# A change to a kernel

A Trainium2 kernel in raw Bass. Each change is traced through the code before it is run; then its result is given, and at the end why.

## The inputs

From the reference program:

~~~python
kernel_name = 'mk_conv_preact_d2_conv_nchw256_r2_5adcac'
_drawn_inputs = setup_inputs
def setup_inputs(seed: int=0):
    np.random.seed(seed)
    _w = jnp.asarray
    def _rec_inputs():
        import jax
        import jax.numpy as jnp
        _gk = jax.random.key(seed)
        x = -0.0003929 + 0.9999 * jax.random.normal(jax.random.fold_in(_gk, 1), (16, 128, 32, 32), jnp.float32)
        return x
    x = _rec_inputs()
    def _L0_conv_setup():
        import jax, jax.numpy as jnp
        import numpy as np
        from jax import lax
        BN_EPS = 1e-05
        key = jax.random.key(seed)
        ks = jax.random.split(key, 4)
        B, C1, H, W = (16, 128, 32, 32)
        E, C2, K = (4, 128, 3)
        x = jax.random.normal(ks[0], (B, C1, H, W), dtype=jnp.float32)
        w_route = jax.random.normal(ks[1], (E, C1), dtype=jnp.float32) * 0.02
        b_route = jnp.zeros((E,), dtype=jnp.float32)
        w_experts = jax.random.normal(ks[2], (E, C2, C1, K, K), dtype=jnp.float32) * 0.02
        bn_gamma = jnp.ones((C2,), dtype=jnp.float32)
        bn_beta = jnp.zeros((C2,), dtype=jnp.float32)
        bn_mean = jnp.zeros((C2,), dtype=jnp.float32)
        bn_var = jnp.ones((C2,), dtype=jnp.float32)
        return {'x': x, 'w_route': w_route, 'b_route': b_route, 'w_experts': w_experts, 'bn_gamma': bn_gamma, 'bn_beta': bn_beta, 'bn_mean': bn_mean, 'bn_var': bn_var}
    _L0_conv_all = _L0_conv_setup()
    _L0_conv_in = {k: v for k, v in _L0_conv_all.items() if k in ('w_route', 'b_route', 'w_experts', 'bn_gamma', 'bn_beta', 'bn_mean', 'bn_var')}
    del _L0_conv_all
    def _L1_conv_setup():
        import jax, jax.numpy as jnp
        import numpy as np
        key = jax.random.key(seed)
        kx, kw = jax.random.split(key)
        x = jax.random.normal(kx, (32, 128, 56, 56), dtype=jnp.float32)
        W = jax.random.normal(kw, (128, 128, 3, 3), dtype=jnp.float32)
        return {'x': x, 'W': W}
    _L1_conv_all = _L1_conv_setup()
    _L1_conv_in = {k: v for k, v in _L1_conv_all.items() if k in ('W',)}
    del _L1_conv_all
    return {'x': x, 'L0_conv_w_route': _L0_conv_in['w_route'], 'L0_conv_b_route': _L0_conv_in['b_route'], 'L0_conv_w_experts': _L0_conv_in['w_experts'], 'L0_conv_bn_gamma': _L0_conv_in['bn_gamma'], 'L0_conv_bn_beta': _L0_conv_in['bn_beta'], 'L0_conv_bn_mean': _L0_conv_in['bn_mean'], 'L0_conv_bn_var': _L0_conv_in['bn_var'], 'L1_conv_W': _L1_conv_in['W']}
def setup_inputs(seed=0):
    import zlib
    import numpy as np
    out = dict(_drawn_inputs(seed))
    spreads = {'L0_conv_b_route': (0.0, 0.381),
     'L0_conv_bn_gamma': (1.0, 0.2),
     'L0_conv_bn_beta': (0.0, 0.1),
     'L0_conv_bn_mean': (0.0, 0.1),
     'L0_conv_bn_var': (1.0, 0.2)}
    factors = {'L0_conv_w_route': 52.774}
    for name, (base, spread) in spreads.items():
        noise = np.random.default_rng([zlib.crc32(name.encode()), seed]).standard_normal(out[name].shape)
        drawn = base * np.exp(spread * noise) if base else spread * noise
        out[name] = jnp.asarray(drawn.astype(out[name].dtype))
    for name, factor in factors.items():
        out[name] = (out[name] * factor).astype(out[name].dtype)
    return out
~~~

## The kernel

This version passes the check below. Parts that the changes do not touch are left out, as marked.

~~~python
from contextlib import ExitStack
import numpy as np
import concourse.bass as bass
from concourse import mybir
F32 = mybir.dt.float32
F16 = mybir.dt.float16
I32 = mybir.dt.int32
ALU = mybir.AluOpType
ACT = mybir.ActivationFunctionType
B, C, H, W = 16, 128, 32, 32
E, K = 4, 3
HW = H * W
GSIZE = 4
PH = H + 2
KCO = K * C
BANK = 512
GN_EPS = 1e-5
BN_EPS = 1e-5
ACT_SCALE = 256.0
ROOT_HW = 32.0
TILES, TROWS = H // 4, 4
POINTS = 6
M1, M2, P1, P2, P0, PINF = range(POINTS)
INVERSE_SCALE = -1.0 / 6.0
# ... lines 25 to 42 stand in the diff
            return ctx.enter_context(nc.sbuf_tensor(name, shape, dt))
        def psum(name, shape):
            return ctx.enter_context(nc.psum_tensor(name, shape, F32))
        def sem(name):
# ... lines 47 to 56 stand in the diff
        minus = sb("minus", [C, BANK])
        sums = sb("sums", [C, TILES, 2, W])
        diffs = sb("diffs", [C, TILES, 2, W])
# ... lines 60 to 65 left out
        ws_raw = sb("ws_raw", [C, K * KCO])
        ws = sb("ws", [C, K * KCO], F16)
        prm = sb("prm", [C, P_COLS])
# ... lines 69 to 77 stand in the diff
        bn_mscale = sb("bn_mscale", [C, 1])
        bn_shift = sb("bn_shift", [C, 1])
        bn_direct = sb("bn_direct", [C, 1])
# ... lines 81 to 93 stand in the diff
        ysum = sb("ysum", [C, B])
        zr = sb("zr", [C, B])
        pooled = sb("pooled", [C, B, E])
        th = sb("th", [C, B, E])
        route = sb("route", [C, B, E])
        pb = psum("pb", [C, TILES, 2, W])
        pa = psum("pa", [C, TILES, 2, W])
        pe_ = psum("pe_", [C, TILES, 2, W])
# ... lines 102 to 109 stand in the diff
        zeroed = sem("zeroed")
        gdist_ready = sem("gdist_ready")
        gge_ready = sem("gge_ready")
        gmat_ready = sem("gmat_ready")
        bn_ve_ready = sem("bn_ve_ready")
        bn_rs_ready = sem("bn_rs_ready")
# ... lines 116 to 133 stand in the diff
        th_ready = sem("th_ready")
        route_ready = sem("route_ready")
        xn_ready = sem("xn_ready")
        mix_first = sem("mix_first")
        mixed = sem("mixed")
# ... lines 139 to 142 left out
        v_ready = sem("v_ready")
        direct_ready = sem("direct_ready")
        m_ready = sem("m_ready")
# ... lines 146 to 161 left out
        ND = 1
# ... lines 163 to 168 stand in the diff
            return ap.rearrange("p t k w -> p (t k w)")
        def wait(eng, s, n):
            if n > 0:
                eng.wait_ge(s, n)
# ... lines 173 to 181 stand in the diff
            return (IN if c < LAG else MID), (2 if c < B else 1)
        def small_bank(c):
            return pc[:, c - 1, :] if c in (1, 2) else ps[:]
        def gnm(c, a, b):
            return small_bank(c)[:, 2 * c + a:2 * c + b]
        def gvar(c, a, b):
            return small_bank(c)[:, 64 + 2 * c + a:64 + 2 * c + b]
# ... lines 189 to 194 left out
        def wait_h(eng, i):
            if i == B - 1:
                eng.wait_ge(h_ready, h_before(i) + 2)
            elif i in DVE_RESIDUAL:
                eng.wait_ge(h_ready, h_before(i) + 1)
            else:
# ... lines 201 to 207 stand in the diff
                return ((BANK, BANK + BANK // 2), (0, BANK), (BANK + BANK // 2, HW))
            return ((0, BANK), (BANK, HW))
# ... lines 210 to 218 left out
        def _(sp):
            def load(i):
# ... lines 221 to 228 stand in the diff
            load_row(G0, 0)
            load_row(G2, 2)
            load(2)
            load(3)
            sp.dma_start(ws_raw[:], ws_v).then_inc(ws_loaded, 16)
            for i in range(4, B):
                sp.wait_ge(x_loaded[i - 3], 16)
# ... lines 236 to 249 left out
        def _(pool):
            g = nc.gpsimd
            def power(c):
                a, b = cols(c)
                pool.wait_ge(ve_ready, c + 1)
                g.tensor_tensor(rstd[:, c, a:b], ve[:, c, a:b], nhalf[:, a:b], ALU.pow).then_inc(rstd_ready, 1)
            def residual(i):
                pool.wait_ge(silu_ready, silus(i))
                g.dma_start(img(i), flat3(y[i % 2][:]), accum_op=ALU.add).then_inc(added[i % 2], 16)
            def add_output(i):
                pool.wait_ge(h_stored[i], 16)
                pool.wait_ge(evacuated, i + 1)
# ... lines 262 to 270 stand in the diff
            g.tensor_tensor(bn_rs[:], bn_ve[:], nhalf[:, 0:1], ALU.pow).then_inc(bn_rs_ready, 1)
            for c in range(LAG):
# ... lines 273 to 283 left out
        def _(pe):
# ... lines 285 to 288 left out
            def group_means(c):
                a, b = cols(c)
                if b > IN:
                    pe.wait_ge(nm_in_ready, c + 1)
# ... lines 293 to 328 stand in the diff
                    c0, c1 = reach(kx, 0, W, W)
                    mm = mm_(bank[:, :, j, c0:c1], weights[:, kx * C:(kx + 1) * C],
                             V[t % 2][:, :, k, c0 + kx - 1:c1 + kx - 1], start=(n == 0), stop=(n == K - 1))
                return mm
# ... lines 333 to 340 left out
            def plus_points(t):
# ... lines 342 to 344 left out
                for j, k in enumerate((P1, P2)):
                    pe.wait_ge(kernel_ready, 4 * r + k + 1)
                    mm = point(t, pa, j, k, UM[t % 2][:, k, :])
                mm.then_inc(m_ready, 1)
            def end_points(t):
                r = rank(t)
# ... lines 351 to 357 stand in the diff
                r0, r1 = reach(ky, first // W, last // W, H)
                c0, c1 = reach(kx, 0, W, W)
                rows = conv_psum(first, last).rearrange("p (h w) -> p h w", w=W)
                mm = mm_(rows[:, r0 - first // W:r1 - first // W, c0:c1], ws[:, tap * C:(tap + 1) * C],
# ... lines 362 to 372 left out
            def sign_conv_last():
                i = B - 1
                one, two, three = out_parts(i)
                for part, (first, last) in ((0, two), (0, one), (1, one), (1, two), (0, three), (1, three)):
# ... lines 377 to 384 left out
                    if part == 0 and (first, last) == three:
                        pe.wait_ge(sums_ready, 2 * (B - ND))
                    for tap in TAP_ORDER:
                        product(i, part, tap, first, last)
            pe.wait_ge(zeroed, 2)
            warm(WARM[0])
# ... lines 391 to 423 stand in the diff
                    sign_conv_last()
# ... lines 425 to 437 stand in the diff
            activation = nc.scalar.activation
            def mean_in(i):
                act.wait_ge(x_loaded[i], 16)
                wait(act, nm_in_ready, i)
                activation(junk["mean"][:], img(i), ACT.Identity, scale=-1.0 / (HW * ROOT_HW),
                           accum_out=nm[:, i, IN:IN + 1]).then_inc(nm_in_ready, 1)
            def var_in(i):
                act.wait_ge(nm_in_ready, i + 1)
                wait(act, var_in_ready, i)
                activation(junk["var"][:], img(i), ACT.Square, bias=nm[:, i, IN:IN + 1], scale=1.0 / ROOT_HW,
                           accum_out=var[:, i, IN:IN + 1]).then_inc(var_in_ready, 1)
# ... lines 449 to 453 left out
            def var_mid(i):
                c = i + LAG
                wait_h(act, i)
                act.wait_ge(nm_mid_ready, i + 1)
                wait(act, var_mid_ready, i)
                activation(junk["mid"][:], img(i), ACT.Square, bias=nm[:, c, MID:MID + 1], scale=1.0 / ROOT_HW,
                           accum_out=var[:, c, MID:MID + 1]).then_inc(var_mid_ready, 1)
# ... lines 461 to 478 stand in the diff
                act.wait_ge(logits_ready, i + 1)
                activation(th[:, i, :], logits(i), ACT.Tanh, scale=0.5).then_inc(th_ready, 1)
                act.wait_ge(th_ready, i + 1)
# ... lines 482 to 499 stand in the diff
            def copy_minus(t):
                r = rank(t)
                act.wait_ge(m_ready, 3 * r + 1)
                wait(act, sums_ready, 2 * r)
                activation(minus[:], flat3(pb[:]), ACT.Copy).then_inc(minus_ready, 1)
            def silu(i):
# ... lines 506 to 511 left out
                elif i < B - 1:
                    act.wait_ge(y_ready, 4 * (rank(i) + 1))
                    activation(flat3(y[i % 2][:]), flat3(y[i % 2][:]), ACT.Silu, bias=bn_shift[:, 0:1],
                               scale=bn_tiles[:, 0:1], accum_out=ysum[:, i:i + 1]).then_inc(silu_ready, 1)
                else:
                    for half in range(2):
                        act.wait_ge(y_ready, 4 * rank(i) + 4 + 2 * half)
                        part = flat3(y[i % 2][:, half * (TILES // 2):(half + 1) * (TILES // 2), :, :])
                        activation(part, part, ACT.Silu, bias=bn_shift[:, 0:1], scale=bn_tiles[:, 0:1]) \
# ... lines 521 to 527 stand in the diff
                    activation(hi[i % 2][:, first:last, :], img(i).rearrange("p (h w) -> p h w", h=H)[:, first:last, :],
                               ACT.Identity, bias=nbias[:, c, MID:MID + 1], scale=rstd[:, c, MID:MID + 1]) \
                        .then_inc(hi_ready, 1)
            def split_hn(i):
                c = i + LAG
                wait(act, lo_ready, i)
                activation(hn[:], img(i), ACT.Identity, bias=nbias[:, c, MID:MID + 1],
                           scale=rstd[:, c, MID:MID + 1]).then_inc(hn_ready, 1)
            def evacuate(i):
                act.wait_ge(conv_ready, 2 * (i + 1))
# ... lines 538 to 596 stand in the diff
        def _(dve):
# ... lines 598 to 616 stand in the diff
                v.tensor_tensor(bn_full[:], bn_rs[:], prm[:, P_GAMMA:P_GAMMA + 1], ALU.mult).then_inc(bn_ready, 1)
                dve.wait_ge(bn_ready, 1)
                v.tensor_tensor(bn_mscale[:], bn_full[:], prm[:, P_MEAN:P_MEAN + 1], ALU.mult).then_inc(bn_ready, 1)
                v.tensor_scalar(bn_direct[:], bn_full[:], 1.0 / ACT_SCALE, None, ALU.mult).then_inc(bn_ready, 1)
                v.tensor_scalar(bn_tiles[:], bn_full[:], INVERSE_SCALE / ACT_SCALE, None, ALU.mult) \
                 .then_inc(bn_ready, 1)
# ... lines 623 to 665 stand in the diff
                if e == 1:
# ... lines 667 to 678 stand in the diff
                                       op0=ALU.mult, op1=ALU.add).then_inc(even_ready, 1)
# ... lines 680 to 686 stand in the diff
                 .then_inc(kernel_ready, 1)
                dve.wait_ge(even_ready, 2 * r + 2)
                v.scalar_tensor_tensor(out=um[:, first + 1, :], in0=u[:, G1, :], scalar=2.0 * sign,
                                       in1=even[:, 1, :], op0=ALU.mult, op1=ALU.add).then_inc(kernel_ready, 1)
# ... lines 691 to 700 stand in the diff
            def transform(i):
                if i < ND or i >= B:
# ... lines 703 to 717 left out
            def inverse_sums(t):
                r = rank(t)
                dve.wait_ge(minus_ready, r + 1)
                dve.wait_ge(m_ready, 3 * r + 2)
                v.tensor_tensor(flat3(sums[:]), flat3(pa[:]), minus[:], ALU.add).then_inc(sums_ready, 1)
                v.tensor_tensor(flat3(diffs[:]), flat3(pa[:]), minus[:], ALU.subtract).then_inc(sums_ready, 1)
# ... lines 724 to 739 left out
            def inverse_outer(t):
                r, yt = rank(t), y[t % 2]
                dve.wait_ge(outer_ready, 2 * r + 2)
                dve.wait_ge(m_ready, 3 * r + 3)
                for a, b in ((0, TILES // 2), (TILES // 2, TILES)) if t == B - 1 else ((0, TILES),):
                    for k, row, scale in ((0, 0, K_ZERO), (1, 3, K_INF)):
                        v.scalar_tensor_tensor(out=yt[:, a:b, row, :], in0=pe_[:, a:b, k, :], scalar=scale,
                                               in1=outer[:, a:b, k, :], op0=ALU.mult, op1=ALU.add) \
                         .then_inc(y_ready, 1)
            def residual(i):
                dve.wait_ge(silu_ready, silus(i))
                v.tensor_tensor(img(i), flat3(y[i % 2][:]), img(i), ALU.add).then_inc(h_ready, 1)
            def residual_last():
                i = B - 1
                for half in range(2):
                    dve.wait_ge(silu_ready, i + 1 + half)
                    part = img(i)[:, half * BANK:(half + 1) * BANK]
                    rows = flat3(y[i % 2][:, half * (TILES // 2):(half + 1) * (TILES // 2), :, :])
# ... lines 758 to 764 stand in the diff
                dve.wait_ge(hi_ready, i + 1 + (i == B - 1))
                if i >= 2:
                    dve.wait_ge(conv_ready, 2 * (i - 1))
                v.tensor_tensor(flat(lo[i % 2][:]), hn[:], flat(hi[i % 2][:]), ALU.subtract).then_inc(lo_ready, 1)
            def output_part(i, n):
                first, last = out_parts(i)[n]
                dve.wait_ge(conv_ready, 2 * i + 1 + n)
                part = img(i)[:, first:last]
# ... lines 773 to 856 stand in the diff
    from concourse.bass_utils import run_bass_kernel_spmd
# ... lines 858 to 872 left out
~~~

## The check

Each version is built for the chip and then run in the instruction-level simulator with its race detector on. The run must end, and the outputs must be finite and agree with the reference within bounds. A version can fail by a data race, a semaphore race, a deadlock, NaN or inf, wrong values, a read of memory that it has not written, or a refusal by the build. The simulator fills memory that was never written with NaN and refuses most reads of bytes that still belong to an earlier tile.

## Change 1, to the kernel above

~~~diff
--- before.py
+++ after.py
@@ -25,18 +25,21 @@
 K_ZERO, K_INF = -1.5, -6.0
 G0, G2, G1 = 0, 1, 2
 KX_ORDER = (1, 0, 2)
+DIRECT_PARTS = ((G1, (1,)), (G1, (0, 2)), (G0, (0, 1, 2)), (G2, (0, 1, 2)))
 TAP_ORDER = (4, 3, 5, 1, 0, 2, 7, 6, 8)
 MID, IN = 0, 1
 LAG = 3
 CHAINS = B + LAG
 LATE = 2
-WARM = (9, 4)
+RING = 3
+QUARTERS = 4
+WARM = (7, 3)
 P_GAMMA, P_BETA, P_MEAN, P_VAR, P_WROUTE, P_BROUTE, P_COLS = 0, 1, 2, 3, 4, 8, 12
 def build(nc, x, w_experts, w_sign, params, out):
     x_v = x.rearrange("b c h w -> b c (h w)")
     out_v = out.rearrange("b c h w -> b c (h w)")
     we_v = w_experts.rearrange("p k e x o -> p k e (x o)")
-    x_halves = x.rearrange("b c (s h) w -> b s c (h w)", s=2)
+    x_quarters = x.rearrange("b c (s h) w -> b s c (h w)", s=QUARTERS)
     ws_v = w_sign.rearrange("p y x o -> p (y x o)")
     with ExitStack() as ctx:
         def sb(name, shape, dt=F32):
@@ -47,10 +50,10 @@
             return ctx.enter_context(nc.semaphore(name))
         X = sb("X", [C, B * HW])
         we = sb("we", [C, E, K, KCO])
-        U = [sb(f"U{p}", [C, K, KCO]) for p in range(2)]
+        U = [sb(f"U{p}", [C, K, KCO]) for p in range(RING)]
         UM = [sb(f"UM{p}", [C, 4, KCO]) for p in range(2)]
         even = sb("even", [C, 2, KCO])
-        xn = [sb(f"xn{p}", [C, PH, W]) for p in range(2)]
+        xn = [sb(f"xn{p}", [C, PH, W]) for p in range(RING)]
         e_rows = sb("e_rows", [C, TILES, TROWS, W])
         f_rows = sb("f_rows", [C, TILES, 2, W])
         V = [sb(f"V{p}", [C, TILES, POINTS, W]) for p in range(2)]
@@ -69,9 +72,10 @@
         ones = sb("ones", [C, C])
         gdist = sb("gdist", [C, C], I32)
         gge = sb("gge", [C, C])
+        gsum = sb("gsum", [C, C])
         gmat = sb("gmat", [C, C])
-        gmat_hw = sb("gmat_hw", [C, C])
         nhalf = sb("nhalf", [C, 2])
+        epsilon = sb("epsilon", [C, 1])
         bn_ve = sb("bn_ve", [C, 1])
         bn_rs = sb("bn_rs", [C, 1])
         bn_full = sb("bn_full", [C, 1])
@@ -81,13 +85,15 @@
         bn_tiles = sb("bn_tiles", [C, 1])
         bshare = sb("bshare", [C, E])
         wroute = sb("wroute", [C, E])
-        halves = {i: sb(f"halves{i}", [C, 2, 6]) for i in (0, 1, B - 1)}
+        parts = {i: sb(f"parts{i}", [C, n, 6]) for i, n in ((0, QUARTERS), (1, 2), (B - 1, 2))}
         agg = {i: sb(f"agg{i}", [C, 2]) for i in (0, 1, B - 1)}
         junk = {n: sb(f"junk_{n}", [C, HW]) for n in ("mean", "var", "mid")}
         warm_out = sb("warm_out", [C, 1])
         nm = sb("nm", [C, CHAINS, 2])
         var = sb("var", [C, CHAINS, 2])
+        dev = sb("dev", [C, B])
         dev2 = sb("dev2", [C, CHAINS, 2])
+        spread = sb("spread", [C, CHAINS, 2])
         ve = sb("ve", [C, CHAINS, 2])
         rstd = sb("rstd", [C, CHAINS, 2])
         nbias = sb("nbias", [C, CHAINS, 2])
@@ -102,8 +108,8 @@
         pc = psum("pc", [C, 2, BANK])
         pd = psum("pd", [C, 2, BANK])
         ps = psum("ps", [C, BANK])
-        x_half_loaded = sem("x_half_loaded")
-        x_loaded = [sem(f"x_loaded{i}") for i in range(B)]
+        x_quarter_loaded = [sem(f"x_quarter_loaded{q}") for q in range(QUARTERS)]
+        x_loaded = {i: sem(f"x_loaded{i}") for i in range(1, B)}
         we_loaded = [sem(f"we_loaded{g}") for g in range(K)]
         ws_loaded = sem("ws_loaded")
         prm_loaded = sem("prm_loaded")
@@ -116,18 +122,21 @@
         bn_ready = sem("bn_ready")
         route_prm_ready = sem("route_prm_ready")
         ws_ready = sem("ws_ready")
-        halves_ready = sem("halves_ready")
+        parts_ready = sem("parts_ready")
         agg_ready = sem("agg_ready")
         nm_in_ready = sem("nm_in_ready")
         nm_mid_ready = sem("nm_mid_ready")
         var_in_ready = sem("var_in_ready")
         var_mid_ready = sem("var_mid_ready")
         gnm_ready = sem("gnm_ready")
+        dev_ready = sem("dev_ready")
         dev2_ready = sem("dev2_ready")
+        spread_ready = sem("spread_ready")
         gvar_ready = sem("gvar_ready")
         ve_ready = sem("ve_ready")
         rstd_ready = sem("rstd_ready")
-        nbias_ready = sem("nbias_ready")
+        nbias_mid_ready = sem("nbias_mid_ready")
+        nbias_in_ready = sem("nbias_in_ready")
         zr_ready = sem("zr_ready")
         pooled_ready = sem("pooled_ready")
         logits_ready = sem("logits_ready")
@@ -163,6 +172,9 @@
         DVE_RESIDUAL = (0, B - 2, B - 1)
         def img(i):
             return X[:, i * HW:(i + 1) * HW]
+        def quarter(q):
+            n = HW // QUARTERS
+            return img(0)[:, q * n:(q + 1) * n]
         def flat(ap):
             return ap.rearrange("p a b -> p (a b)")
         def flat3(ap):
@@ -173,9 +185,13 @@
         def rank(t):
             return max(t - ND, 0)
         def mixes_before(t):
-            return K * (E - 1) * min(t, ND) + (E - 1) * rank(t)
+            return len(DIRECT_PARTS) * (E - 1) * min(t, ND) + (E - 1) * rank(t)
         def firsts_before(t):
-            return K * min(t, ND) + rank(t)
+            return len(DIRECT_PARTS) * min(t, ND) + rank(t)
+        def kernel_part(u, part):
+            g, taps = DIRECT_PARTS[part]
+            row = u[:, g, :].rearrange("p (k n) -> p k n", k=K)
+            return row[:, taps[0]:taps[-1] + 1:max(taps[-1] - taps[0], 2) if len(taps) == 2 else 1, :]
         def direct_bank(i):
             return (pc, pd)[i + 2 - ND]
         def cols(c):
@@ -201,7 +217,7 @@
                 eng.wait_ge(added[i % 2], 16 * (dma_added_before(i) + 1))
         def silus(i):
             return i + 1 + (i == B - 1)
-        def dev2s(c):
+        def columns_to(c):
             return sum(cols(k)[1] - cols(k)[0] for k in range(c + 1))
         def out_parts(i):
             if i == B - 1:
@@ -221,8 +237,8 @@
                 sp.dma_start(img(i), x_v[i, :, :]).then_inc(x_loaded[i], 16)
             def load_row(slot, row):
                 sp.dma_start(we[:, :, slot, :], we_v[:, row, :, :]).then_inc(we_loaded[slot], 16)
-            sp.dma_start(img(0)[:, 0:BANK], x_halves[0, 0, :, :]).then_inc(x_half_loaded, 16)
-            sp.dma_start(img(0)[:, BANK:HW], x_halves[0, 1, :, :]).then_inc(x_loaded[0], 16)
+            for q in (0, 2):
+                sp.dma_start(quarter(q), x_quarters[0, q, :, :]).then_inc(x_quarter_loaded[q], 16)
             sp.dma_start(prm[:], params).then_inc(prm_loaded, 16)
             load(1)
             load_row(G1, 1)
@@ -262,9 +278,10 @@
                 g.dma_start(out_v[i, :, :], ev[i % 2][:], accum_op=ALU.add).then_inc(out_added[i % 2], 16)
             g.memset(nhalf[:], -0.5).then_inc(zeroed, 1)
             g.memset(ones[:], 1.0).then_inc(zeroed, 1)
+            g.memset(epsilon[:], GN_EPS / ACT_SCALE ** 2).then_inc(zeroed, 1)
             g.iota(gdist[:], [[GSIZE, C // GSIZE], [0, GSIZE]], base=0, channel_multiplier=-1) \
              .then_inc(gdist_ready, 1)
-            for p in range(2):
+            for p in range(RING):
                 g.memset(xn[p][:, 0:PH:PH - 1, :], 0.0).then_inc(zeroed, 1)
             pool.wait_ge(zeroed, 1)
             pool.wait_ge(bn_ve_ready, 1)
@@ -293,36 +310,33 @@
                 if a == MID:
                     pe.wait_ge(nm_mid_ready, c - LAG + 1)
                 if c > 2:
-                    last = 1 if c == 3 else c
-                    pe.wait_ge(nbias_ready, last)
-                    pe.wait_ge(zr_ready, min(last, B))
-                    pe.wait_ge(th_ready, min(last, B))
-                mm_(gnm(c, a, b), gmat[:], nm[:, c, a:b], start=True, stop=True).then_inc(gnm_ready, 1)
+                    wait(pe, nbias_mid_ready, c - LAG)
+                    pe.wait_ge(nbias_in_ready, min(c, B))
+                    pe.wait_ge(dev_ready, min(c, B))
+                    pe.wait_ge(th_ready, min(c, B))
+                mm_(gnm(c, a, b), gsum[:], nm[:, c, a:b], start=True, stop=True).then_inc(gnm_ready, 1)
             def group_vars(c):
                 a, b = cols(c)
-                if b > IN:
-                    pe.wait_ge(var_in_ready, c + 1)
-                if a == MID:
-                    pe.wait_ge(var_mid_ready, c - LAG + 1)
-                pe.wait_ge(dev2_ready, dev2s(c))
-                mm_(gvar(c, a, b), gmat[:], var[:, c, a:b], start=True, stop=False)
-                mm_(gvar(c, a, b), gmat_hw[:], dev2[:, c, a:b], start=False, stop=True).then_inc(gvar_ready, 1)
+                pe.wait_ge(spread_ready, columns_to(c))
+                mm_(gvar(c, a, b), gmat[:], spread[:, c, a:b], start=True, stop=True).then_inc(gvar_ready, 1)
             def route_logits(i):
                 pe.wait_ge(pooled_ready, i + 1)
                 mm_(logits(i), ones[:], pooled[:, i, :], start=True, stop=True).then_inc(logits_ready, 1)
-            def direct_part(i, n, half):
-                slot, ky = ((G1, 1), (G0, 0), (G2, 2))[n]
-                pe.wait_ge(xn_ready, 1 if i == n == half == 0 else i + 2)
-                pe.wait_ge(mixed, mixes_before(i) + (E - 1) * (n + 1))
+            def direct_part(i, part, half):
+                slot, taps = DIRECT_PARTS[part]
+                ky = {G0: 0, G1: 1, G2: 2}[slot]
+                last = part == len(DIRECT_PARTS) - 1
+                pe.wait_ge(xn_ready, 1 if i == part == half == 0 else i + 2)
+                pe.wait_ge(mixed, mixes_before(i) + (E - 1) * (part + 1))
                 r0, r1 = reach(ky, half * (H // 2), (half + 1) * (H // 2), H)
                 rows = direct_bank(i)[:, half, :].rearrange("p (h w) -> p h w", w=W)
-                for kx in KX_ORDER:
+                for kx in taps:
                     c0, c1 = reach(kx, 0, W, W)
                     mm = mm_(rows[:, r0 - half * (H // 2):r1 - half * (H // 2), c0:c1],
-                             U[i % 2][:, slot, kx * C:(kx + 1) * C],
-                             xn[i % 2][:, r0 + ky:r1 + ky, c0 + kx - 1:c1 + kx - 1],
-                             start=(n == 0 and kx == KX_ORDER[0]), stop=(n == K - 1 and kx == KX_ORDER[-1]))
-                if n == K - 1:
+                             U[i % RING][:, slot, kx * C:(kx + 1) * C],
+                             xn[i % RING][:, r0 + ky:r1 + ky, c0 + kx - 1:c1 + kx - 1],
+                             start=(part == 0), stop=(last and kx == taps[-1]))
+                if last:
                     mm.then_inc(direct_ready, 1)
             def point(t, bank, j, k, weights):
                 for n, kx in enumerate(KX_ORDER):
@@ -351,7 +365,7 @@
                 pe.wait_ge(v_ready, 5 * r + 5)
                 wait(pe, y_ready, 4 * r)
                 for j, (k, slot) in enumerate(((P0, G0), (PINF, G2))):
-                    mm = point(t, pe_, j, k, U[t % 2][:, slot, :])
+                    mm = point(t, pe_, j, k, U[t % RING][:, slot, :])
                 mm.then_inc(m_ready, 1)
             def product(i, part, tap, first, last):
                 ky, kx = tap // K, tap % K
@@ -391,33 +405,34 @@
             pe.wait_ge(gmat_ready, 2)
             group_means(0)
             group_vars(0)
+            route_logits(0)
             group_means(1)
             group_vars(1)
-            route_logits(0)
-            route_logits(1)
             warm(WARM[1])
             direct_part(0, 0, 0)
             direct_part(0, 0, 1)
             direct_part(0, 1, 0)
+            route_logits(1)
+            direct_part(0, 1, 1)
+            direct_part(0, 2, 0)
             group_means(2)
-            direct_part(0, 1, 1)
+            direct_part(0, 2, 1)
             group_vars(2)
-            direct_part(0, 2, 0)
+            direct_part(0, 3, 0)
             route_logits(2)
-            direct_part(0, 2, 1)
+            direct_part(0, 3, 1)
             for t in range(1, B + 1):
+                c = t + LAG - 1
                 if t < B:
                     minus_points(t)
                     if t == 1:
-                        group_means(t + LAG - 1)
+                        group_means(c)
                     else:
-                        group_vars(t + LAG - 1)
+                        group_vars(c)
                     plus_points(t)
                     if t == 1:
-                        group_vars(t + LAG - 1)
+                        group_vars(c)
                     end_points(t)
-                    if t + LAG - 1 < B:
-                        route_logits(t + LAG - 1)
                 if t == 1:
                     pe.wait_ge(ws_ready, 1)
                 if t == B:
@@ -425,13 +440,15 @@
                 else:
                     sign_half(t - 1, 0, 0)
                     sign_half(t - 1, 0, 1)
+                    if c < B:
+                        route_logits(c)
                     if t == B - 1:
-                        group_means(t + LAG)
+                        group_means(c + 1)
                     sign_half(t - 1, 1, 0)
                     if t < B - 1:
-                        group_means(t + LAG)
+                        group_means(c + 1)
                     else:
-                        group_vars(t + LAG)
+                        group_vars(c + 1)
                     sign_half(t - 1, 1, 1)
         @block.scalar
         def _(act):
@@ -461,18 +478,44 @@
             def deviations(c):
                 a, b = cols(c)
                 act.wait_ge(gnm_ready, c + 1)
+                if b > IN:
+                    act.wait_ge(nm_in_ready, c + 1)
+                    act.wait_ge(var_in_ready, c + 1)
+                if a == MID:
+                    act.wait_ge(nm_mid_ready, c - LAG + 1)
+                    act.wait_ge(var_mid_ready, c - LAG + 1)
                 for k in range(a, b):
                     activation(dev2[:, c, k:k + 1], gnm(c, k, k + 1), ACT.Square, bias=nm[:, c, k:k + 1],
-                               scale=-1.0).then_inc(dev2_ready, 1)
+                               scale=-1.0 / ROOT_HW).then_inc(dev2_ready, 1)
+                if b > IN:
+                    activation(dev[:, c:c + 1], gnm(c, IN, IN + 1), ACT.Identity, bias=nm[:, c, IN:IN + 1],
+                               scale=-1.0 / ROOT_HW).then_inc(dev_ready, 1)
+                for k in range(a, b):
+                    act.wait_ge(dev2_ready, columns_to(c) - (b - 1 - k))
+                    activation(spread[:, c, k:k + 1], dev2[:, c, k:k + 1], ACT.Identity, bias=var[:, c, k:k + 1],
+                               scale=float(HW)).then_inc(spread_ready, 1)
+            def variance(c):
+                a, b = cols(c)
+                act.wait_ge(gvar_ready, c + 1)
+                activation(ve[:, c, a:b], gvar(c, a, b), ACT.Identity, bias=epsilon[:, 0:1],
+                           scale=1.0 / ACT_SCALE ** 2).then_inc(ve_ready, 1)
+            def bias(c, k):
+                act.wait_ge(rstd_ready, c + 1)
+                activation(nbias[:, c, k:k + 1], gnm(c, k, k + 1), ACT.Copy,
+                           scale=rstd[:, c, k:k + 1]).then_inc((nbias_mid_ready, nbias_in_ready)[k], 1)
+            def pooled_plane(i):
+                act.wait_ge(dev_ready, i + 1)
+                activation(zr[:, i:i + 1], dev[:, i:i + 1], ACT.Copy, scale=rstd[:, i, IN:IN + 1]) \
+                    .then_inc(zr_ready, 1)
             def normalise(i):
-                act.wait_ge(nbias_ready, i + 1)
-                if i - 2 >= ND:
-                    act.wait_ge(v_ready, 5 * (rank(i - 2) + 1))
-                elif i - 2 >= 0:
-                    act.wait_ge(direct_ready, 2 * (i - 1))
+                if i - RING >= ND:
+                    act.wait_ge(v_ready, 5 * (rank(i - RING) + 1))
+                elif i - RING >= 0:
+                    act.wait_ge(direct_ready, 2 * (i - RING + 1))
                 normalise_rows(i, 0, H)
             def normalise_rows(i, first, last):
-                activation(xn[i % 2][:, 1 + first:1 + last, :],
+                act.wait_ge(nbias_in_ready, i + 1)
+                activation(xn[i % RING][:, 1 + first:1 + last, :],
                            img(i).rearrange("p (h w) -> p h w", h=H)[:, first:last, :], ACT.Identity,
                            bias=nbias[:, i, IN:IN + 1], scale=rstd[:, i, IN:IN + 1]).then_inc(xn_ready, 1)
             def routing(i):
@@ -482,18 +525,19 @@
                 activation(route[:, i, :], th[:, i, :], ACT.Copy, bias=0.5, scale=0.5).then_inc(route_ready, 1)
             def mix(i):
                 act.wait_ge(route_ready, i + 1)
-                if i - 2 >= ND:
-                    act.wait_ge(m_ready, 3 * (rank(i - 2) + 1))
-                elif i - 2 >= 0:
-                    act.wait_ge(direct_ready, 2 * (i - 1))
+                if i - RING >= ND:
+                    act.wait_ge(m_ready, 3 * (rank(i - RING) + 1))
+                elif i - RING >= 0:
+                    act.wait_ge(direct_ready, 2 * (i - RING + 1))
                 for g in range(K):
                     act.wait_ge(we_loaded[g], 16)
-                activation(flat(U[i % 2][:]), flat(we[:, 0, :, :]), ACT.Copy,
+                activation(flat(U[i % RING][:]), flat(we[:, 0, :, :]), ACT.Copy,
                            scale=route[:, i, 0:1]).then_inc(mix_first, 1)
-            def mix_first_row(i, g):
+            def mix_first_part(i, part):
                 act.wait_ge(route_ready, i + 1)
-                act.wait_ge(we_loaded[g], 16)
-                activation(U[i % 2][:, g, :], we[:, 0, g, :], ACT.Copy, scale=route[:, i, 0:1]).then_inc(mix_first, 1)
+                act.wait_ge(we_loaded[DIRECT_PARTS[part][0]], 16)
+                activation(kernel_part(U[i % RING], part), kernel_part(we[:, 0, :, :], part), ACT.Copy,
+                           scale=route[:, i, 0:1]).then_inc(mix_first, 1)
             def sign_weights():
                 act.wait_ge(ws_loaded, 16)
                 activation(ws[:], ws_raw[:], ACT.Sign).then_inc(ws_ready, 1)
@@ -521,7 +565,7 @@
                             .then_inc(silu_ready, 1)
             def split_hi(i):
                 c = i + LAG
-                act.wait_ge(nbias_ready, c + 1)
+                act.wait_ge(nbias_mid_ready, i + 1)
                 if i >= 2:
                     act.wait_ge(conv_ready, 2 * (i - 1))
                 for first, last in ((0, H // 2 + 1), (H // 2 + 1, H)) if i == B - 1 else ((0, H),):
@@ -538,59 +582,76 @@
                 if i >= 2:
                     act.wait_ge(out_added[i % 2], 16 * (i // 2))
                 activation(ev[i % 2][:], flat(pc[:]), ACT.Copy, scale=1.0 / ACT_SCALE).then_inc(evacuated, 1)
+            for q in (1, 3):
+                act.dma_start(quarter(q), x_quarters[0, q, :, :]).then_inc(x_quarter_loaded[q], 16)
             act.wait_ge(zeroed, 1)
             activation(warm_out[:], nhalf[:, 0:1], ACT.Silu)
-            act.wait_ge(zeroed, 4)
-            act.wait_ge(nm_in_ready, 1)
+            act.wait_ge(zeroed, 3 + RING)
             deviations(0)
-            act.wait_ge(nm_in_ready, 2)
-            deviations(1)
-            act.wait_ge(nbias_ready, 1)
+            variance(0)
+            bias(0, IN)
+            pooled_plane(0)
             normalise_rows(0, 0, H // 2 + 1)
             routing(0)
-            mix_first_row(0, G1)
+            mix_first_part(0, 0)
+            deviations(1)
+            mix_first_part(0, 1)
             normalise_rows(0, H // 2 + 1, H)
-            mix_first_row(0, G0)
-            mix_first_row(0, G2)
+            variance(1)
+            mix_first_part(0, 2)
+            bias(1, IN)
+            pooled_plane(1)
+            normalise(1)
+            mix_first_part(0, 3)
             routing(1)
-            normalise(1)
             mix(1)
             mean_in(2)
             var_in(2)
             deviations(2)
             mean_in(3)
-            sign_weights()
+            variance(2)
+            bias(2, IN)
+            pooled_plane(2)
             normalise(2)
             routing(2)
-            var_in(3)
+            mix(2)
             silu(0)
             mean_mid(0)
-            mix(2)
+            var_in(3)
             for t in range(1, B):
+                c = t + LAG - 1
                 if t == 1:
                     copy_minus(t)
-                    var_mid(t - 1)
-                    deviations(t + LAG - 1)
+                var_mid(t - 1)
+                deviations(c)
+                if t == 1:
+                    sign_weights()
                 else:
-                    var_mid(t - 1)
-                    deviations(t + LAG - 1)
                     copy_minus(t)
+                variance(c)
                 if t >= 2:
                     evacuate(t - 2)
+                bias(c, MID)
                 split_hi(t - 1)
+                if c < B:
+                    bias(c, IN)
+                    pooled_plane(c)
                 split_hn(t - 1)
-                if t + 2 < B:
-                    normalise(t + 2)
-                    routing(t + 2)
+                if c < B:
+                    normalise(c)
                 silu(t)
                 if t < B - 1:
                     mean_mid(t)
-                if t + 2 < B:
-                    mix(t + 2)
-                if t + LAG < B:
-                    mean_in(t + LAG)
-                    var_in(t + LAG)
+                if c + 1 < B:
+                    mean_in(c + 1)
+                if c < B:
+                    routing(c)
+                    mix(c)
+                if c + 1 < B:
+                    var_in(c + 1)
             deviations(CHAINS - 1)
+            variance(CHAINS - 1)
+            bias(CHAINS - 1, MID)
             split_hi(B - 1)
             split_hn(B - 1)
         @block.vector
@@ -598,19 +659,19 @@
             v = nc.vector
             def group_matrix():
                 dve.wait_ge(gdist_ready, 1)
-                v.tensor_scalar(gge[:], gdist[:], -float(GSIZE - 1), 1.0 / GSIZE, ALU.is_ge, ALU.mult) \
+                v.tensor_scalar(gge[:], gdist[:], -float(GSIZE - 1), ROOT_HW / GSIZE, ALU.is_ge, ALU.mult) \
                  .then_inc(gge_ready, 1)
                 dve.wait_ge(gge_ready, 1)
-                v.scalar_tensor_tensor(out=gmat[:], in0=gdist[:], scalar=0.0, in1=gge[:], op0=ALU.is_le,
+                v.scalar_tensor_tensor(out=gsum[:], in0=gdist[:], scalar=0.0, in1=gge[:], op0=ALU.is_le,
                                        op1=ALU.mult).then_inc(gmat_ready, 1)
                 dve.wait_ge(gmat_ready, 1)
-                v.tensor_scalar(gmat_hw[:], gmat[:], float(HW), None, ALU.mult).then_inc(gmat_ready, 1)
+                v.tensor_scalar(gmat[:], gsum[:], 1.0 / ROOT_HW, None, ALU.mult).then_inc(gmat_ready, 1)
             def parameters():
                 dve.wait_ge(prm_loaded, 16)
                 v.tensor_scalar(bn_ve[:], prm[:, P_VAR:P_VAR + 1], BN_EPS, None, ALU.add).then_inc(bn_ve_ready, 1)
                 v.tensor_scalar(bshare[:], prm[:, P_BROUTE:P_BROUTE + E], 1.0 / C, None, ALU.mult) \
                  .then_inc(route_prm_ready, 1)
-                v.tensor_scalar(wroute[:], prm[:, P_WROUTE:P_WROUTE + E], ROOT_HW / ACT_SCALE, None, ALU.mult) \
+                v.tensor_scalar(wroute[:], prm[:, P_WROUTE:P_WROUTE + E], -ROOT_HW / ACT_SCALE, None, ALU.mult) \
                  .then_inc(route_prm_ready, 1)
             def batch_norm():
                 dve.wait_ge(bn_rs_ready, 1)
@@ -623,43 +684,30 @@
                 dve.wait_ge(bn_ready, 2)
                 v.tensor_tensor(bn_shift[:], prm[:, P_BETA:P_BETA + 1], bn_mscale[:], ALU.subtract) \
                  .then_inc(bn_ready, 1)
-            def half_stats(i, half):
-                v.bn_stats(halves[i][:, half, :], img(i)[:, half * BANK:(half + 1) * BANK]).then_inc(halves_ready, 1)
+            def part_stats(i, n):
+                size = HW // parts[i].shape[1]
+                v.bn_stats(parts[i][:, n, :], img(i)[:, n * size:(n + 1) * size]).then_inc(parts_ready, 1)
             def aggregate(i, c, k, nm_ready, var_ready):
-                n = 1 + (0, 1, B - 1).index(i)
-                dve.wait_ge(halves_ready, 2 * n)
-                v.bn_aggr(agg[i][:], halves[i][:]).then_inc(agg_ready, 1)
-                dve.wait_ge(agg_ready, n)
+                dve.wait_ge(parts_ready, {0: QUARTERS, 1: QUARTERS + 2, B - 1: QUARTERS + 4}[i])
+                v.bn_aggr(agg[i][:], parts[i][:]).then_inc(agg_ready, 1)
+                dve.wait_ge(agg_ready, 1 + (0, 1, B - 1).index(i))
                 v.tensor_scalar(nm[:, c, k:k + 1], agg[i][:, 0:1], -1.0 / ROOT_HW, None, ALU.mult) \
                  .then_inc(nm_ready, 1)
                 v.tensor_scalar(var[:, c, k:k + 1], agg[i][:, 1:2], 1.0, None, ALU.mult).then_inc(var_ready, 1)
-            def variance(c):
-                a, b = cols(c)
-                dve.wait_ge(gvar_ready, c + 1)
-                v.tensor_scalar(ve[:, c, a:b], gvar(c, a, b), 1.0 / ACT_SCALE ** 2, GN_EPS / ACT_SCALE ** 2,
-                                ALU.mult, ALU.add).then_inc(ve_ready, 1)
-            def biases(c):
-                a, b = cols(c)
-                dve.wait_ge(rstd_ready, c + 1)
-                v.scalar_tensor_tensor(out=nbias[:, c, a:b], in0=gnm(c, a, b), scalar=ROOT_HW,
-                                       in1=rstd[:, c, a:b], op0=ALU.mult, op1=ALU.mult).then_inc(nbias_ready, 1)
-                if c < B:
-                    v.scalar_tensor_tensor(out=zr[:, c:c + 1], in0=gnm(c, IN, IN + 1), scalar=nm[:, c, IN:IN + 1],
-                                           in1=rstd[:, c, IN:IN + 1], op0=ALU.subtract, op1=ALU.mult) \
-                     .then_inc(zr_ready, 1)
             def pool_routes(c):
                 if c < B:
                     dve.wait_ge(zr_ready, c + 1)
                     v.scalar_tensor_tensor(out=pooled[:, c, :], in0=wroute[:], scalar=zr[:, c:c + 1], in1=bshare[:],
                                            op0=ALU.mult, op1=ALU.add).then_inc(pooled_ready, 1)
-            def mix_row(i, n):
-                g = (G1, G0, G2)[n]
-                dve.wait_ge(mix_first, K * i + n + 1)
+            def mix_part(i, part):
+                n = len(DIRECT_PARTS) * i + part
+                dve.wait_ge(mix_first, n + 1)
                 for e in range(1, E):
                     if e > 1:
-                        dve.wait_ge(mixed, mixes_before(i) + (E - 1) * n + e - 1)
-                    v.scalar_tensor_tensor(out=U[i % 2][:, g, :], in0=we[:, e, g, :], scalar=route[:, i, e:e + 1],
-                                           in1=U[i % 2][:, g, :], op0=ALU.mult, op1=ALU.add).then_inc(mixed, 1)
+                        dve.wait_ge(mixed, (E - 1) * n + e - 1)
+                    u = kernel_part(U[i % RING], part)
+                    v.scalar_tensor_tensor(out=u, in0=kernel_part(we[:, e, :, :], part), scalar=route[:, i, e:e + 1],
+                                           in1=u, op0=ALU.mult, op1=ALU.add).then_inc(mixed, 1)
             def mix(i, e):
                 if i < ND or i >= B:
                     return
@@ -667,12 +715,12 @@
                     dve.wait_ge(mix_first, firsts_before(i) + 1)
                 else:
                     dve.wait_ge(mixed, mixes_before(i) + e - 1)
-                v.scalar_tensor_tensor(out=flat(U[i % 2][:]), in0=flat(we[:, e, :, :]), scalar=route[:, i, e:e + 1],
-                                       in1=flat(U[i % 2][:]), op0=ALU.mult, op1=ALU.add).then_inc(mixed, 1)
+                v.scalar_tensor_tensor(out=flat(U[i % RING][:]), in0=flat(we[:, e, :, :]), scalar=route[:, i, e:e + 1],
+                                       in1=flat(U[i % RING][:]), op0=ALU.mult, op1=ALU.add).then_inc(mixed, 1)
             def even_rows(i):
                 if i < ND or i >= B:
                     return
-                u = U[i % 2]
+                u = U[i % RING]
                 dve.wait_ge(mixed, mixes_before(i + 1))
                 v.tensor_tensor(even[:, 0, :], u[:, G0, :], u[:, G2, :], ALU.add).then_inc(even_ready, 1)
                 v.scalar_tensor_tensor(out=even[:, 1, :], in0=u[:, G2, :], scalar=4.0, in1=u[:, G0, :],
@@ -680,7 +728,7 @@
             def kernel_rows(i, sign):
                 if i < ND or i >= B:
                     return
-                u, um, r = U[i % 2], UM[i % 2], rank(i)
+                u, um, r = U[i % RING], UM[i % 2], rank(i)
                 first = M1 if sign < 0 else P1
                 dve.wait_ge(even_ready, 2 * r + 1)
                 v.tensor_tensor(um[:, first, :], even[:, 0, :], u[:, G1, :], ALU.subtract if sign < 0 else ALU.add) \
@@ -691,10 +739,10 @@
             def transform_sums(i):
                 if i < ND or i >= B:
                     return
-                rows = lambda first: xn[i % 2][:, first:first + H, :].rearrange("p (t k) w -> p t (k w)", k=TROWS)
+                rows = lambda first: xn[i % RING][:, first:first + H, :].rearrange("p (t k) w -> p t (k w)", k=TROWS)
                 dve.wait_ge(xn_ready, i + 2)
-                v.scalar_tensor_tensor(out=flat3(e_rows[:]), in0=flat(xn[i % 2][:, 0:H, :]), scalar=-4.0,
-                                       in1=flat(xn[i % 2][:, 2:2 + H, :]), op0=ALU.mult, op1=ALU.add) \
+                v.scalar_tensor_tensor(out=flat3(e_rows[:]), in0=flat(xn[i % RING][:, 0:H, :]), scalar=-4.0,
+                                       in1=flat(xn[i % RING][:, 2:2 + H, :]), op0=ALU.mult, op1=ALU.add) \
                  .then_inc(e_ready, 1)
                 v.tensor_tensor(f_rows[:].rearrange("p t k w -> p t (k w)"), rows(2)[:, :, W:3 * W],
                                 rows(0)[:, :, W:3 * W], ALU.subtract).then_inc(f_ready, 1)
@@ -758,7 +806,7 @@
                     v.tensor_tensor(part, rows, part, ALU.add).then_inc(h_ready, 1)
                 for half in range(2):
                     dve.wait_ge(h_ready, h_before(i) + half + 1)
-                    half_stats(i, half)
+                    part_stats(i, half)
                 aggregate(i, CHAINS - 1, MID, nm_mid_ready, var_mid_ready)
             def low_part(i):
                 dve.wait_ge(hn_ready, i + 1)
@@ -773,84 +821,59 @@
                 v.scalar_tensor_tensor(out=part, in0=conv_psum(first, last), scalar=1.0 / ACT_SCALE, in1=part,
                                        op0=ALU.mult, op1=ALU.add).then_inc(out_ready, 1)
             group_matrix()
-            dve.wait_ge(x_half_loaded, 16)
-            half_stats(0, 0)
-            dve.wait_ge(x_loaded[0], 16)
-            half_stats(0, 1)
+            for q in range(QUARTERS):
+                dve.wait_ge(x_quarter_loaded[q], 16)
+                part_stats(0, q)
             aggregate(0, 0, IN, nm_in_ready, var_in_ready)
             parameters()
+            dve.wait_ge(route_prm_ready, 2)
             dve.wait_ge(x_loaded[1], 16)
-            half_stats(1, 0)
-            half_stats(1, 1)
+            part_stats(1, 0)
+            pool_routes(0)
+            part_stats(1, 1)
             aggregate(1, 1, IN, nm_in_ready, var_in_ready)
-            variance(0)
-            dve.wait_ge(route_prm_ready, 2)
-            biases(0)
-            pool_routes(0)
-            variance(1)
-            biases(1)
+            mix_part(0, 0)
+            mix_part(0, 1)
+            batch_norm()
+            mix_part(0, 2)
             pool_routes(1)
-            batch_norm()
-            mix_row(0, 0)
-            mix_row(0, 1)
-            mix_row(0, 2)
+            mix_part(0, 3)
             transform_sums(1)
             transform(1)
             mix(1, 1)
-            variance(2)
             mix(1, 2)
-            biases(2)
+            mix(1, 3)
             pool_routes(2)
-            mix(1, 3)
             even_rows(1)
             kernel_rows(1, -1)
             kernel_rows(1, 1)
-            transform_sums(2)
-            transform(2)
-            residual(0)
-            mix(2, 1)
             for t in range(1, B):
-                c = t + LAG - 1
+                transform_sums(t + 1)
                 if t == 1:
-                    variance(c)
-                    inverse_sums(t)
-                    biases(c)
-                    pool_routes(c)
-                    inverse_inner(t)
-                    inverse_outer(t)
-                    mix(t + 1, 2)
-                    low_part(t - 1)
-                    mix(t + 1, 3)
-                    even_rows(t + 1)
-                    kernel_rows(t + 1, -1)
-                    kernel_rows(t + 1, 1)
-                else:
+                    residual(0)
+                transform(t + 1)
+                if t > 1:
                     mix(t + 1, 1)
-                    mix(t + 1, 2)
-                    mix(t + 1, 3)
-                    even_rows(t + 1)
-                    variance(c)
-                    kernel_rows(t + 1, -1)
-                    biases(c)
-                    pool_routes(c)
-                    kernel_rows(t + 1, 1)
-                    inverse_sums(t)
-                    inverse_inner(t)
-                    inverse_outer(t)
-                    low_part(t - 1)
-                transform_sums(t + 2)
-                if t in DVE_RESIDUAL and ND <= t < B - 1:
-                    residual(t)
-                transform(t + 2)
-                if t == B - 1:
-                    residual_last()
-                    variance(CHAINS - 1)
-                    biases(CHAINS - 1)
-                    output_part(B - 2, 0)
-                    output_part(B - 2, 1)
-                    low_part(B - 1)
-                    for n in range(len(out_parts(B - 1))):
-                        output_part(B - 1, n)
+                if t - 1 in DVE_RESIDUAL and t - 1 >= ND:
+                    residual(t - 1)
+                inverse_sums(t)
+                inverse_inner(t)
+                inverse_outer(t)
+                if t == 1:
+                    mix(t + 1, 1)
+                low_part(t - 1)
+                mix(t + 1, 2)
+                pool_routes(t + LAG - 1)
+                mix(t + 1, 3)
+                even_rows(t + 1)
+                kernel_rows(t + 1, -1)
+                kernel_rows(t + 1, 1)
+            residual_last()
+            output_part(B - 2, 0)
+            output_part(B - 2, 1)
+            low_part(B - 1)
+            for n in range(len(out_parts(B - 1))):
+                output_part(B - 1, n)
 def kernel(x, L0_conv_w_route, L0_conv_b_route, L0_conv_w_experts, L0_conv_bn_gamma, L0_conv_bn_beta,
            L0_conv_bn_mean, L0_conv_bn_var, L1_conv_W):
     import concourse.bacc as bacc
~~~

### Trace

1. Hunks in order.
- Constants: `DIRECT_PARTS` (four parts), `RING = 3`, `QUARTERS = 4`, `WARM`.
- Buffers: `U` and `xn` become rings of three; `gsum`, `epsilon`, `dev`, `spread` and `parts` arrive; `gmat_hw` and `halves` go.
- Semaphores: four `x_quarter_loaded`; `x_loaded` becomes a dict from 1; `dev_ready`, `spread_ready`; `nbias_ready` splits in two.
- Helpers: `quarter`, `kernel_part`, `mixes_before`, `firsts_before`, `columns_to`.
- Pool: a third early memset and three `xn` border memsets.
- PE: `gsum`/`gmat` products, one matmul per variance, four direct parts, logits moved.
- ACT: `variance`, `bias`, `pooled_plane` and two quarter loads join; loop reordered.
- DVE: variance and biases leave; `transform_sums`, `residual` and mixes reordered.

2. Arithmetic. `gge` is 32/4 = 8 and `gsum` is 8 inside a group. `nm` is -mean/32, so gnm = -(group mean). `gmat` = `gsum`/32 = 1/4. `dev` = (group mean - mean)/32, `dev2` is its square, `spread` = 1024·dev2 + var, and gvar averages four channels. `ve` multiplies by 1/256² and adds `epsilon` = GN_EPS/256². `nbias` = gnm·rstd, which replaces the old 32·gnm·rstd with the smaller gnm. `zr` = dev·rstd has the opposite sign of the old one, and `wroute` now carries `-ROOT_HW / ACT_SCALE`. The values agree.

3. Startup. `zeroed` counts nhalf, ones, epsilon, three borders = 6; ACT waits `3 + RING` = 6 before `epsilon` or `xn` is used. PE waits 2 for `ones`, still the second memset. Quarters 0 and 2 load on SP, 1 and 3 on ACT, each with its own semaphore. `parts_ready` reaches 4, 6, 8 and `aggregate` waits exactly those. SP's visible `x_loaded[i - 3]` starts at 1. Closed.

4. `kernel_part`: [C,384] becomes [C,3,128]. Taps (1,) give 1:2:1, (0,2) give 0:3:2, (0,1,2) give 0:3:1. Does writing taps 0 and 2 clash with PE reading tap 1? PE reads bytes 128..255 of the row in elements, the writers 0..127 and 256..383: disjoint. A detector that took only bounding ranges could object, but point-wise strided `V` slices are already written and read in stages. `mix_first` gives 4 for image 0 and `firsts_before(1)` = 4; `mixed` gives 12 and `mixes_before(1)` = 12. `direct_part` waits 3, 6, 9, 12. Both halves open their own `pd` bank with `part == 0`, kx = 1, covering all columns and rows. Closed.

5. Ring reuse. `mix(3)` waits `direct_ready` 2, covering `U[0]`; `mix(4)` waits `m_ready` 3, the end points of image 1, after which PE has also waited for the kernel rows DVE read from that `U`. `normalise(4)` waits `v_ready` 5. But `UM` stays at two: formerly `mix(i)` waited for image i-2, now only i-3. Can `kernel_rows(t+1)` overwrite `UM` while PE reads it for t-1? DVE in trip t runs `inverse_sums(t)` first, waiting `m_ready` 3r+2, i.e. PE past `plus_points(t)`, and the Trainium skill's TensorE page states matmuls start and complete in program order. Closed. Likewise `V`: `transform(t+1)` in trip t overwrites the buffer of t-1, and `inverse_outer(t-1)` in the trip before waited its `m_ready` 3r+3.

6. Small PSUM banks; the PSUM page makes any two engines on one bank and quadrant a collision.
- `group_vars(c)` waits `spread_ready`, after ACT's `dev2` and `dev` reads of gnm (ACT is FIFO).
- `route_logits(c)` waits `pooled_ready`, from `zr_ready`, issued after `variance(c)` and every `bias(c, ...)`, so ACT's reads are over.
- `group_means(c+1)` waits `nbias_mid_ready`, `nbias_in_ready`, `dev_ready`, `th_ready`; for c+1 = 3 these are 0, 3, 3, 3; for 18 they are 15, 16, 16, 16.
- Chains 1 and 2 occupy `pc`; image 0's convolution follows `group_means(3)`, whose `nbias_in_ready` 3 and `th_ready` 3 retire their reads. The lines defining `logits` are left out; whichever bank, `pooled_plane(1)` and `pooled_plane(2)` follow the previous `routing` on ACT. Closed.

7. ACT read-after-write. `spread` waits `dev2_ready` at `columns_to(c) - (b - 1 - k)`: for chain 3, columns 3+2 = 5, so 4 then 5. `dev_ready` i+1 guards `zr`; `rstd_ready` guards `bias`; `nbias_in_ready` guards `normalise_rows` and `nbias_mid_ready` t guards `split_hi(t-1)`. Every `var`, `nm` read has its wait. Operands are [C,1] pointers and PSUM inputs, legal on ScalarE.

8. Prologue deadlock. PE `route_logits(0)` needs `pool_routes(0)`, which DVE reaches after `part_stats(1, 0)`; of the chains, `zr` 1 needs only chain 0. ACT `deviations(1)` needs `aggregate(1)`, next on DVE. ACT `routing(1)` needs PE past `direct_part(0, 1, 0)` (`mixed` 6; `mix_first` 2 already issued) and `pool_routes(1)`, after `mix_part(0, 2)` (`mix_first` 3 issued). `deviations(2)` needs PE past `direct_part(0, 2, 0)`, `mixed` 9. `routing(2)` needs `pool_routes(2)`, after `mix(1, 3)`, fed by `mix(1)` and `normalise(1)`. ACT `var_mid(0)` needs `residual(0)`, in DVE trip 1 after `transform_sums(2)`, fed by `normalise(2)`. All move forward.

9. Middle trip, t = 5, c = 7. ACT `deviations(7)` uses the means from PE trip 4; `copy_minus(5)` follows PE `minus_points(5)`; `variance(7)` follows `group_vars(7)`. DVE finishes `inverse_outer(5)` without needing `silu(5)`; `low_part(4)` needs `split_hn(4)`, before `silu(5)`; `pool_routes(7)` needs `pooled_plane(7)`, also earlier. `routing(7)` waits for PE `route_logits(7)`, behind only `sign_half(4, 0, *)`. `group_means(8)` then waits `th_ready` 8, `mean_in(8)` and `mean_mid(5)`, all issued by ACT before or at that routing. No cycle. Pool's loop is left out; its visible producers keep their order of rstd before silu.

10. Last trips. `var_mid(14)` on ACT waits `residual(14)`, in DVE trip 15; DVE trip 14 must finish first: `mix(15, 2)` uses `mix_first` from ACT trip 13, `low_part(13)` uses `split_hn(13)` before `silu(14)`, and `conv_ready` 24 is PE's past. PE's `group_means(17)` stalls for `mean_mid(14)` but holds nothing that DVE wants before `residual(14)`. In trip 15 `group_means(18)` waits `residual_last`, which needs `silu(15)` and `low_part(14)` (`conv_ready` 26); both arrive. The DVE increments of `nm_mid_ready` and `var_mid_ready` follow ACT's fifteenth through `silu(15)`.

11. Space. Growth is 4608 + 4352 bytes plus about half a KiB. The visible buffers leave a few KiB, but six allocation lines are left out, so no total forms; a residual risk of refusal.

12. Forecast. No printed line yields a wrong value, race or cycle. The riskiest new access is the double-buffered `UM` behind a triple ring, closed by `dve.wait_ge(m_ready, 3 * r + 2)` ahead of `kernel_rows(t + 1, ...)`. A pass is expected, with unseen space and Pool order the remaining doubt.

Verdict before the run: it passes the check (chance of passing: 83 in 100).

### Result

The version passed the check. It also gave the right result on a Trainium2 chip.

## Why change 1 passed

A near version failed with a data race:

~~~text
PsumBankConflict: PSUM bank conflict (core 0): PE WRITE(ps) and the earlier Activation READ(ps) both use PSUM bank 7, partitions 0-31, and nothing orders them: the earlier instruction is Activation instruction #6 and engine PE is only synchronized with Activation instructions through #5.
Prior Instruction I-1552 : ACT Activation out=[dt.float32@dev_set:[[16, 128], [1, 1]]] in=[dt.float32@ps_set+1:[[512, 128], [1, 1]], dt.float32@nm_set+1:[[38, 128], [1, 1]], -0.03125, 0] func=ActivationFunctionType.Identity  update:S[dev_ready]++1
[cut]
~~~

From that version to this one (the hunks that bear on the fault; 5 others are left out):

~~~diff
--- before.py
+++ after.py
@@ -488,4 +488,7 @@
                     activation(dev2[:, c, k:k + 1], gnm(c, k, k + 1), ACT.Square, bias=nm[:, c, k:k + 1],
                                scale=-1.0 / ROOT_HW).then_inc(dev2_ready, 1)
+                if b > IN:
+                    activation(dev[:, c:c + 1], gnm(c, IN, IN + 1), ACT.Identity, bias=nm[:, c, IN:IN + 1],
+                               scale=-1.0 / ROOT_HW).then_inc(dev_ready, 1)
                 for k in range(a, b):
                     act.wait_ge(dev2_ready, columns_to(c) - (b - 1 - k))
@@ -501,7 +504,4 @@
                 activation(nbias[:, c, k:k + 1], gnm(c, k, k + 1), ACT.Copy,
                            scale=rstd[:, c, k:k + 1]).then_inc((nbias_mid_ready, nbias_in_ready)[k], 1)
-            def deviation_in(i):
-                activation(dev[:, i:i + 1], gnm(i, IN, IN + 1), ACT.Identity, bias=nm[:, i, IN:IN + 1],
-                           scale=-1.0 / ROOT_HW).then_inc(dev_ready, 1)
             def pooled_plane(i):
                 act.wait_ge(dev_ready, i + 1)
@@ -589,5 +589,4 @@
             act.wait_ge(zeroed, 3 + RING)
             deviations(0)
-            deviation_in(0)
             variance(0)
             bias(0, IN)
~~~

The easiest place to break was the new `dev` read of the group mean. For chain 0, `small_bank(c)` is `ps[:]`, so ACT reads `gnm(0, IN, IN + 1)` from the bank that `group_vars(0)` then writes through `gvar`. PE's only wait there is `pe.wait_ge(spread_ready, columns_to(c))`. Here `dev` is issued inside `deviations(c)` ahead of the `spread` activation, so the `spread` increment comes after both the `dev2` and `dev` reads on ACT's queue, which the Trainium skill's PSUM page calls strict FIFO.

The near version issued it as `deviation_in(0)` after `deviations(0)`, behind the `spread` increment that releases PE. Its message names an ACT Identity from `ps_set+1` and `nm_set+1` into `dev_set` with scale -0.03125, which is chain 0's `dev`. PE is synchronized through #5, likely `spread`, and the read is #6. The PE write is likely `group_vars(0)`; the message names only `ps`.

The rule, from the message and the PSUM page: two engines on one bank and the same partitions must be ordered, even at different columns. The page says the hardware does not arbitrate or stall, and raises `PSUM_COLLISION`. The failing order on a chip: not run.

The trace in hindsight. The forecast was right. Step 6 decided it: "`group_vars(c)` waits `spread_ready`, after ACT's `dev2` and `dev` reads of gnm". Step 12 ranked `UM` first; the near run broke at `ps`.

Step 11 is false twice. "about half a KiB": `parts` adds 48 bytes, `dev` 64, `spread` 152, `epsilon` 4, while `gsum` replaces `gmat_hw`; that is 268 bytes. "The visible buffers leave a few KiB": the printed ones total about 171 KiB, leaving about 37 of 208. Step 9's "behind only `sign_half(4, 0, *)`" is too short: `plus_points(5)` and `end_points(5)` also stand ahead of `route_logits(7)` on PE. Its conclusion holds, because `inverse_outer(5)` on DVE already waits for both.

The pass settles space, Pool's order and the bounding-range doubt of step 4. Steps 6, 9, 10 and 11 leaned on left-out lines, among them `logits`, `mean_mid` and six allocation lines.

To carry over. When a new ScalarE read of a PSUM bank is added, check that it is, or is issued before, the ScalarE instruction whose increment releases the next PE write to that bank, even if the two touch different columns.
